# Rotary multi-head attention block followed by a routed mixture-of-experts feed-forward

A Trainium2 kernel in raw Bass, and a series of changes to it. Each change is traced through the code, then its result is given.

The attention part handles eight batches with one program per engine, a prologue for batch 0, a hardware loop over the middle batches and an epilogue. In each batch the tensor engine makes score tiles in the two halves of `ps_s`, the vector engine takes their maxima, the scalar engine exponentiates transposed scores from the three banks of `ps_ring`, and GpSimd adds pairs of probabilities and turns the sine terms. The next batch is normalised, transposed, projected and rotated during the sixteen head steps of the current one and the step after them, and the output product of a batch runs at the start of the next. Every hand-over is a semaphore, mostly a `Counter` whose threshold is `b * self.per + k`. The experts part then routes rows of `x1` through shared and selected experts in the same style.

## The inputs

The reference program's inputs, by name, type and shape:

~~~text
L0_attn_x: float32 [8, 512, 512]
L0_attn_w_attn: float32 [512, 576]
L0_attn_w_out: float32 [512, 512]
L0_ffn_router_w: float32 [512, 8]
L0_ffn_gate_w: float32 [8, 512, 512]
L0_ffn_up_w: float32 [8, 512, 512]
L0_ffn_down_w: float32 [8, 512, 512]
L0_ffn_shared_gate_w: float32 [512, 512]
L0_ffn_shared_up_w: float32 [512, 512]
L0_ffn_shared_down_w: float32 [512, 512]
~~~

## The kernel

This version passes the check below. Parts that the changes do not touch are left out, as marked.

~~~python
import concourse.bass as bass
from concourse import mybir
from contextlib import ExitStack
F32 = mybir.dt.float32
F32R = mybir.dt.float32r
BF16 = mybir.dt.bfloat16
I32 = mybir.dt.int32
U32 = mybir.dt.uint32
ALU = mybir.AluOpType
ACT = mybir.ActivationFunctionType
AX = mybir.AxisListType
P = 128
B, T, D = 8, 512, 512
H, HD = 16, 32
KC = D // P
TT = T // P
GH = P // HD
G = H // GH
NQ = 1 + G
QKV = NQ * P
SCALE = HD ** -0.5
EPS = 1e-5
SROWS = 3 * HD + 1
HALF_SWAP = [(i + HD // 2) % HD for i in range(HD)]
def static_zero(b):
    return isinstance(b, int) and b == 0
class Counter:
    def __init__(self, sem, per):
        self.sem, self.per = sem, per
    def wait(self, eng, b, k):
        v = b * self.per + k
        if not isinstance(v, int) or v > 0:
            eng.wait_ge(self.sem, v)
RING = 3
C_FIRST = 2
USES = {"C": range(C_FIRST, C_FIRST + TT), "T": range(H * KC)}
PER_BANK = {s: [sum(u % RING == k for u in r) for k in range(RING)] for s, r in USES.items()}
A_USES = KC + NQ
C_TILE = 2 * GH
C_STEP = 2
def ring_bank(stage, u):
    return USES[stage][u] % RING
def ring_count(stage, b, u, bank=None):
    k = ring_bank(stage, u) if bank is None else bank
    here = sum(v % RING == k for v in USES[stage][:u + 1])
    if stage == "C":
        return (b + 1) * PER_BANK["T"][k] + b * PER_BANK["C"][k] + here
    return b * (PER_BANK["T"][k] + PER_BANK["C"][k]) + here
def ring_wait(eng, sems, stage, b, u):
    eng.wait_ge(sems[ring_bank(stage, u)], ring_count(stage, b, u))
def ring_take(eng, free, stage, b, u):
    n = ring_count(stage, b, u) - 1
    if not isinstance(n, int) or n > 0:
        eng.wait_ge(free[ring_bank(stage, u)], n)
def ring_wait_all(eng, sems, stage, b, u):
    for k in range(RING):
        eng.wait_ge(sems[k], ring_count(stage, b, u, k))
def terms(pairs):
    two = [(a, c) for (a, _), (c, _) in pairs] + [(l, c) for (_, l), (c, _) in pairs] + \
          [(a, m) for (a, _), (_, m) in pairs]
    return [(a, c, n == 0, n == len(two) - 1) for n, (a, c) in enumerate(two)]
def products(pe, out, pairs):
    for a, c, start, stop in terms(pairs):
        last = pe.matmul(out, a, c, start=start, stop=stop)
    return last
def attention(nc, x, w_attn, w_out, rope, q_dram, x1):
    with ExitStack() as ctx:
        def sb(name, shape, dt=F32):
            return ctx.enter_context(nc.sbuf_tensor(name, shape, dt))
        def sem(name):
            return ctx.enter_context(nc.semaphore(name))
# ... lines 72 to 80 left out
        xT_hi = sb("xT_hi", [P, KC, T], F32R)
        xT_lo = sb("xT_lo", [P, KC, T], F32R)
        stats = sb("stats", [P, TT, 6])
        mv = sb("mv", [P, TT, 2])
        vareps = sb("vareps", [P, TT])
        rstd = sb("rstd", [P, TT])
        q_raw = sb("q_raw", [P, T])
        q_rot = sb("q_rot", [P, 2, T])
        q_swap = sb("q_swap", [P, T])
        q_hi = sb("q_hi", [P, 2, T], F32R)
        q_lo = sb("q_lo", [P, 2, T], F32R)
        q_stack = sb("q_stack", [SROWS, H, T], F32R)
        k_stack = sb("k_stack", [SROWS, T], F32R)
# ... lines 94 to 101 left out
        ps_s = ctx.enter_context(nc.psum_tensor("ps_s", [P, 2, T], F32))
        ps_ring = ctx.enter_context(nc.psum_tensor("ps_ring", [P, RING, 512], F32))
        ps_o = ctx.enter_context(nc.psum_tensor("ps_o", [P, T], F32))
        ps_sum = ctx.enter_context(nc.psum_tensor("ps_sum", [P, T], F32))
        ps_x = ctx.enter_context(nc.psum_tensor("ps_x", [P, 512], F32))
        RAW = (H + 2) * HD
# ... lines 108 to 111 left out
        raw_q_in, raw_o_in, rope_in = sem("raw_q_in"), sem("raw_o_in"), sem("rope_in")
        const_ok, ones_ok = sem("const_ok"), sem("ones_ok")
        w_hi_ok, w_lo_ok = sem("w_hi_ok"), sem("w_lo_ok")
        x_in = Counter(sem("x_in"), 16)
        ln_stats = Counter(sem("ln_stats"), 2 * TT + 1)
        ln_rstd = Counter(sem("ln_rstd"), 1)
        ln_done = Counter(sem("ln_done"), TT)
        a_full = Counter(sem("a_full"), A_USES)
        a_free = Counter(sem("a_free"), A_USES)
        full = [sem(f"ring_full{k}") for k in range(RING)]
        free = [sem(f"ring_free{k}") for k in range(RING)]
        xt_hi = Counter(sem("xt_hi"), KC)
        raw_ok = Counter(sem("raw_ok"), NQ)
# ... lines 125 to 147 left out
        def batches(eng, batch):
            batch(0, True, False)
            with eng.Fori(1, B - 1) as b:
                batch(b, False, False)
            batch(B - 1, False, True)
        KV = NQ - 1
        XT_SLOT = 2 * GH
        def projected(s):
            return s - (XT_SLOT + 2)
        def slot_stored(eng, b, p):
            q_out[p % 2].wait(eng, b, 32 * (p // 2))
        @block.sync
        def _(sp):
            def load_x(b):
                a_full.wait(sp, b - 1, KC)
                sp.dma_start(xa[:, :, :], x[bass.ds(b, 1), :, :].rearrange("b (t p) d -> p (b t) d", p=P)) \
                    .then_inc(x_in.sem, 16)
            def load_residual(b, t):
                x1_out[t % 2].wait(sp, b, 16 * (t // 2))
                sp.dma_start(xres[:, t % 2, :], x[bass.ds(b, 1), t * P:(t + 1) * P, :]
                             .rearrange("b p d -> (b p) d")).then_inc(xr_in[t % 2].sem, 16)
            def store_x1(b, t):
                ring_wait(sp, free, "C", b, t)
                sp.dma_start(x1[bass.ds(b * T + t * P, P), :],
                             xres[:, t % 2, :]).then_inc(x1_out[t % 2].sem, 16)
                if t + 2 < TT:
                    load_residual(b, t + 2)
            def stack(b, g):
                for part, ok, i in ((q_hi, hi_ok, 0), (q_lo, lo_ok, 1)):
                    ok.wait(sp, b, g + 1)
                    sp.dma_start(q_dram[bass.ds(b, 1), g, i, :, :].rearrange("b p t -> (b p) t"),
                                 part[:, g % 2, :].bitcast(F32)).then_inc(q_out[g % 2].sem, 16)
                q_out[g % 2].wait(sp, b, 32 * (g // 2 + 1))
                for r, i in enumerate((0, 1, 0)):
                    sp.dma_start(q_stack[r * HD:(r + 1) * HD, g * GH:(g + 1) * GH, :].bitcast(F32),
                                 q_dram[bass.ds(b, 1), g, i, :, :]
                                 .rearrange("b (j d) t -> d (b j) t", j=GH)).then_inc(q_in[g].sem, 16)
            def shift(b, g):
                x_free.wait(sp, b, 1 + g + 1)
                sp.dma_start(q_stack[SROWS - 1:SROWS, g * GH:(g + 1) * GH, :].bitcast(F32),
                             neg_max.bitcast(F32)).then_inc(shift_in.sem, 16)
            def batch(b, first, last):
                if not last:
                    load_x(b + 1)
                if not first:
                    load_residual(b - 1, 0)
                    load_residual(b - 1, 1)
                    store_x1(b - 1, 0)
                shift(b, 0)
                if not first:
                    for t in range(1, TT):
                        store_x1(b - 1, t)
                for g in range(1, G):
                    shift(b, g)
                if not last:
                    for g in range(G):
                        stack(b + 1, g)
            sp.dma_start(raw_q, w_attn.rearrange("(c p) n -> p c n", p=P)).then_inc(raw_q_in, 16)
            sp.dma_start(xa[:, :, :], x[0, :, :].rearrange("(t p) d -> p t d", p=P)).then_inc(x_in.sem, 16)
            sp.dma_start(cos_sin[:, :, :], rope).then_inc(rope_in, 16)
            sp.dma_start(raw_o, w_out.rearrange("(c p) n -> p c n", p=P)).then_inc(raw_o_in, 16)
            for g in range(G):
                stack(0, g)
            batches(sp, batch)
            load_residual(B - 1, 0)
            load_residual(B - 1, 1)
            for t in range(TT):
                store_x1(B - 1, t)
            for k in range(2):
                x1_out[k].wait(sp, B, 0)
        @block.gpsimd
        def _(pool):
            pool.memset(ident[:, :], 0.0).then_inc(const_ok, 1)
            pool.wait_ge(const_ok, 1)
            pool.affine_select(out=ident[:, :], in_=ident[:, :], compare_op=ALU.not_equal, fill=1.0,
                               base=0, pattern=[[-1, P]], channel_multiplier=1).then_inc(const_ok, 1)
            pool.memset(ones[:, :], 1.0).then_inc(const_ok, 1)
            pool.memset(exponent[:, :], -0.5).then_inc(const_ok, 1)
            def rstd_of(b):
                ln_stats.wait(pool, b, 2 * TT + 1)
                ln_done.wait(pool, b, 0)
                pool.tensor_tensor(rstd[:, :], vareps[:, :], exponent[:, :], ALU.pow).then_inc(ln_rstd.sem, 1)
            def sines(b, p):
                swap_ok.wait(pool, b, p + 1)
                pool.tensor_tensor(q_swap[:, :], q_swap[:, :], cos_sin[:, 1, :],
                                   ALU.mult).then_inc(sin_ok.sem, 1)
            def add_pairs(b, h):
                slot, j = h % (2 * GH), h % GH
                sum_done.wait(pool, b, h // GH)
                for k in range(2):
                    ring_wait_all(pool, free, "T", b, h * KC + 2 * k + 1)
                    pool.tensor_tensor(psums[:, j, k, :], probs[:, slot, 2 * k, :], probs[:, slot, 2 * k + 1, :],
                                       ALU.add).then_inc(pair_ok.sem, 1)
            def batch(b, first, last):
                for s in range(H):
                    p = projected(s - 1)
                    if 0 <= p < NQ and not last:
                        sines(b + 1, p)
                    add_pairs(b, s)
                    if s == GH - 1 and not last:
                        rstd_of(b + 1)
            pool.wait_ge(const_ok, 4)
            rstd_of(0)
            pool.wait_ge(rope_in, 16)
            for p in range(NQ):
                sines(0, p)
            batches(pool, batch)
        @block.scalar
        def _(act):
            def copy(out, in_, scale=1.0):
                return act.activation(out, in_, ACT.Copy, scale=scale)
            act.wait_ge(raw_q_in, 16)
            copy(wq_hi[:, :, 0:D], raw_q[:, :, 0:D]).then_inc(w_hi_ok, 1)
            for r in range(3):
                copy(wq_hi[:, :, D + r * HD:D + (r + 1) * HD], raw_q[:, :, D:D + HD]).then_inc(w_hi_ok, 1)
            copy(wq_hi[:, :, D + 3 * HD:QKV], raw_q[:, :, D + HD:D + 2 * HD]).then_inc(w_hi_ok, 1)
            act.wait_ge(raw_o_in, 16)
            copy(wo_hi[:, :, :], raw_o).then_inc(w_hi_ok, 1)
            def transposed(b, c):
                a_full.wait(act, b, c + 1)
                copy(xT_hi[:, c, :], ps_s[:, c % 2, :]).then_inc(xt_hi.sem, 1)
            def raw(b, p):
                a_full.wait(act, b, KC + p + 1)
                if p == 0:
                    shift_in.wait(act, b, 0)
                swap_ok.wait(act, b, p)
                copy(q_raw[:, :], ps_s[:, (KC + p) % 2, :]).then_inc(raw_ok.sem, 1)
            def high(b, p, first):
                rot_ok.wait(act, b, p + 1)
                slot_stored(act, b, p)
                lo_ok.wait(act, b, max(0, p - 1))
                if not first:
                    ring_wait(act, full, "T", b - 1, min((p + 1) * GH, H) * KC - 1)
                if p == KV:
                    copy(k_stack[0:2 * HD, :], q_rot[0:2 * HD, p % 2, :]).then_inc(k_ok.sem, 1)
                    copy(q_hi[2 * HD:3 * HD, p % 2, :], q_rot[2 * HD:3 * HD, p % 2, :]).then_inc(hi_ok.sem, 1)
                else:
                    copy(q_hi[:, p % 2, :], q_rot[:, p % 2, :]).then_inc(hi_ok.sem, 1)
            def output(b, g, last):
                if g == 0 and not last:
                    a_full.wait(act, b + 1, A_USES)
                o_ok.wait(act, b, g + 1)
                copy(xT_hi[:, g, :], o_all[:, g, :]).then_inc(oT_hi.sem, 1)
            def values(b):
                x_full.wait(act, b, 1)
                pv_done.wait(act, b, 0)
                copy(val[:, :, :], ps_x[:, :].rearrange("p (t d) -> p t d", d=P)[:, :, 3 * HD:P]).then_inc(x_free.sem, 1)
            def shifts(b, g):
                x_full.wait(act, b, 1 + g + 1)
                shift_in.wait(act, b, 16 * g)
                copy(neg_max, ps_x[0:GH * TT, 0:P], scale=-1.0).then_inc(x_free.sem, 1)
            def exps(b, h, first, chunks):
                if not (first and h < 2 * GH) and h % GH == 0 and chunks[0] == 0:
                    pv_done.wait(act, b, (h // GH - 1) * KC)
                    pair_ok.wait(act, b, (h // GH - 1) * GH * 2)
                for c in chunks:
                    u = h * KC + c
                    ring_wait(act, full, "T", b, u)
                    act.activation(probs[:, h % (2 * GH), c, :], ps_ring[:, ring_bank("T", u), :], ACT.Exp,
                                   scale=SCALE).then_inc(free[ring_bank("T", u)], 1)
            def batch(b, first, last):
                shifts(b, 0)
                for s in range(H + 1):
                    p = projected(s - 1)
                    if 0 <= p < NQ and not last:
                        raw(b + 1, p)
                    if s < H:
                        exps(b, s, first, (0, 1))
                    if s % GH == 0 and s // GH + 1 < G:
                        shifts(b, s // GH + 1)
                    if 0 <= p - 1 < NQ and not last:
                        high(b + 1, p - 1, False)
                    if s < H:
                        exps(b, s, first, (2, 3))
                    if XT_SLOT <= s < XT_SLOT + 2 and not last:
                        for k in range(2):
                            transposed(b + 1, 2 * (s - XT_SLOT) + k)
                if not last:
                    values(b + 1)
                for g in range(G):
                    output(b, g, last)
# ... lines 329 to 339 left out
        def _(dve):
            def minus(out, a, b):
                return dve.tensor_tensor(out, a, b.bitcast(F32), ALU.subtract)
            def normalise_stats(b):
                x_in.wait(dve, b, 16)
                for t in range(TT):
                    dve.bn_stats(stats[:, t, :], xa[:, t, :]).then_inc(ln_stats.sem, 1)
                ln_stats.wait(dve, b, TT)
                dve.memset(mark[:, :], 0.0)
                for t in range(TT):
                    dve.bn_aggr(mv[:, t, :], stats[:, t, :]).then_inc(ln_stats.sem, 1)
                ln_stats.wait(dve, b, 2 * TT)
                dve.tensor_scalar(vareps[:, :], mv[:, :, 1], EPS, None, ALU.add).then_inc(ln_stats.sem, 1)
            def normalise(b, t):
                if t == 0:
                    ln_rstd.wait(dve, b, 1)
                dve.tensor_scalar(xa[:, t, :], xa[:, t, :], mv[:, t, 0:1], rstd[:, t:t + 1],
                                  ALU.subtract, ALU.mult).then_inc(ln_done.sem, 1)
            dve.memset(k_stack[SROWS - 1:SROWS, :].bitcast(F32), 1.0).then_inc(ones_ok, 1)
            normalise_stats(0)
            for t in range(TT):
                normalise(0, t)
            dve.wait_ge(w_hi_ok, 6)
            minus(wq_lo[:, :, 0:D], raw_q[:, :, 0:D], wq_hi[:, :, 0:D]).then_inc(w_lo_ok, 1)
            for r in range(3):
                cols = slice(D + r * HD, D + (r + 1) * HD)
                minus(wq_lo[:, :, cols], raw_q[:, :, D:D + HD], wq_hi[:, :, cols]).then_inc(w_lo_ok, 1)
            minus(wq_lo[:, :, D + 3 * HD:QKV], raw_q[:, :, D + HD:D + 2 * HD],
                  wq_hi[:, :, D + 3 * HD:QKV]).then_inc(w_lo_ok, 1)
            minus(wo_lo[:, :, :], raw_o, wo_hi[:, :, :]).then_inc(w_lo_ok, 1)
            dve.wait_ge(rope_in, 16)
            def transposed(b, c):
                xt_hi.wait(dve, b, c + 1)
                minus(xT_lo[:, c, :], ps_s[:, c % 2, :], xT_hi[:, c, :]).then_inc(a_free.sem, 1)
            def swap(b, p):
                rot_ok.wait(dve, b, p)
                raw_ok.wait(dve, b, p + 1)
                dve.tensor_tensor(q_rot[:, p % 2, :], ps_s[:, (KC + p) % 2, :], cos_sin[:, 0, :],
                                  ALU.mult).then_inc(a_free.sem, 1)
                dve.stream_shuffle(q_swap[:, :], q_raw[:, :], HALF_SWAP).then_inc(swap_ok.sem, 1)
            def rotate(b, p):
                a_free.wait(dve, b, KC + p + 1)
                sin_ok.wait(dve, b, p + 1)
                dve.tensor_tensor(q_rot[:, p % 2, :], q_rot[:, p % 2, :], q_swap[:, :],
                                  ALU.add).then_inc(rot_ok.sem, 1)
            def low(b, p):
                hi_ok.wait(dve, b, p + 1)
                if p == KV:
                    minus(k_stack[2 * HD:3 * HD, :], q_rot[2 * HD:3 * HD, p % 2, :],
                          q_hi[2 * HD:3 * HD, p % 2, :]).then_inc(lo_ok.sem, 1)
                else:
                    minus(q_lo[:, p % 2, :], q_rot[:, p % 2, :], q_hi[:, p % 2, :]).then_inc(lo_ok.sem, 1)
            def output(b, g):
                oT_hi.wait(dve, b, g + 1)
                minus(xT_lo[:, g, :], o_all[:, g, :], xT_hi[:, g, :]).then_inc(oT_lo.sem, 1)
            def residual(b, t):
                xr_in[t % 2].wait(dve, b, 16 * (t // 2 + 1))
                ring_wait(dve, full, "C", b, t)
                dve.tensor_tensor(xres[:, t % 2, :], ps_ring[:, ring_bank("C", t), :], xres[:, t % 2, :],
                                  ALU.add).then_inc(free[ring_bank("C", t)], 1)
            def due_residual(b, n):
                t, rest = divmod(n - 1 - C_TILE, KC * 3 // C_STEP)
                if rest == 0 and 1 <= t <= TT:
                    residual(b, t - 1)
            def maximum(b, n):
                s_full.wait(dve, b, n + 1)
                dve.tensor_reduce(maxes[:, n:n + 1], ps_s[:, n % 2, :], AX.X, ALU.max).then_inc(s_free.sem, 1)
            def reciprocal(b, g, q):
                if q == 0:
                    oT_hi.wait(dve, b, 0)
                    sum_done.wait(dve, b, g + 1)
                cols = slice(q * P, (q + 1) * P)
                dve.reciprocal(o_all[:, g, cols], ps_sum[:, cols]).then_inc(rec_ok.sem, 1)
            def weigh(b, g):
                rec_ok.wait(dve, b, (g + 1) * TT)
                pv_done.wait(dve, b, (g + 1) * KC)
                dve.tensor_tensor(o_all[:, g, :], ps_o[:, :], o_all[:, g, :], ALU.mult).then_inc(o_ok.sem, 1)
            def batch(b, first, last):
                for n in range(2 * GH * TT):
                    maximum(b, n)
                    if not first:
                        if n < TT:
                            reciprocal(b - 1, G - 1, n)
                        if n == TT:
                            weigh(b - 1, G - 1)
                        if TT < n <= TT + G:
                            output(b - 1, n - TT - 1)
                        due_residual(b - 1, n)
                for s in range(H + 1):
                    g, j, p = s // GH, s % GH, projected(s - 1)
                    for t in range(TT):
                        if g < 2:
                            maximum(b, ((g + 2) * GH + j) * TT + t)
                        if s == 0 and not first:
                            due_residual(b - 1, 2 * GH * TT + t)
                    if 0 <= p - 1 < NQ and not last:
                        rotate(b + 1, p - 1)
                    if 0 <= p < NQ and not last:
                        swap(b + 1, p)
                    if XT_SLOT <= s < XT_SLOT + 2 and not last:
                        for k in range(2):
                            transposed(b + 1, 2 * (s - XT_SLOT) + k)
                    if 1 <= g < G and j >= 2:
                        for k in range(2):
                            reciprocal(b, g - 1, 2 * (j - 2) + k)
                    if 0 <= p - 1 < NQ and not last:
                        low(b + 1, p - 1)
                    if 1 <= g < G and j == 3:
                        weigh(b, g - 1)
                    if s == GH - 1 and not last:
                        normalise_stats(b + 1)
                    if g == 1 and not last:
                        normalise(b + 1, j)
            for c in range(KC):
                transposed(0, c)
            for p in range(NQ + 1):
                if p >= 1:
                    rotate(0, p - 1)
                if p < NQ:
                    swap(0, p)
                if p >= 1:
                    low(0, p - 1)
            batches(dve, batch)
            for q in range(TT):
                reciprocal(B - 1, G - 1, q)
            weigh(B - 1, G - 1)
            for g in range(G):
                output(B - 1, g)
            for t in range(TT):
                residual(B - 1, t)
        @block.tensor
        def _(pe):
            pe.wait_ge(const_ok, 4)
            pe.wait_ge(ones_ok, 1)
            def take(b, u, first):
                if u >= 2:
                    a_free.wait(pe, b, u - 1)
                elif not first:
                    s_free.wait(pe, b, 0)
            def transposes(b, c, first):
                if c == 0:
                    ln_done.wait(pe, b, TT)
                take(b, c, first)
                for t in range(TT):
# ... lines 484 to 486 left out
            def projection(p):
                cols = slice(p * P, (p + 1) * P)
                return terms([((wq_hi[:, c, cols], wq_lo[:, c, cols]), (xT_hi[:, c, :], xT_lo[:, c, :]))
                              for c in range(KC)])
# ... lines 491 to 501 left out
            def values(b):
                raw_ok.wait(pe, b, NQ)
                x_free.wait(pe, b, 0)
                for t in range(TT):
                    last = pe.transpose(ps_x[:, t * P:(t + 1) * P], q_raw[:, t * P:(t + 1) * P], ident[:, :])
                last.then_inc(x_full.sem, 1)
            def out_products(b, t, part, parts):
                if part == 0:
                    if t == 0:
                        oT_lo.wait(pe, b, G)
                    ring_take(pe, free, "C", b, t)
                rows = slice(t * P, (t + 1) * P)
# ... lines 514 to 518 left out
                if part == parts - 1:
                    last.then_inc(full[ring_bank("C", t)], 1)
            def scores(b, n):
                h, t = n // TT, n % TT
# ... lines 523 to 531 left out
                pe.matmul(ps_s[:, n % 2, :], q_stack[0:3 * HD, h, t * P:(t + 1) * P],
                          k_stack[0:3 * HD, :], start=True, stop=True).then_inc(s_full.sem, 1)
            def max_rows(b, g):
                s_free.wait(pe, b, (g + 1) * GH * TT)
                x_free.wait(pe, b, 1 + g)
                cols = slice(g * GH * TT, (g + 1) * GH * TT)
                pe.transpose(ps_x[0:GH * TT, 0:P], maxes[:, cols], ident[:, :]).then_inc(x_full.sem, 1)
            def scores_by_key(b, h, c):
                if h % GH == 0 and c == 0:
                    shift_in.wait(pe, b, 16 * (h // GH + 1))
                u = h * KC + c
                ring_take(pe, free, "T", b, u)
                pe.matmul(ps_ring[:, ring_bank("T", u), :], k_stack[:, c * P:(c + 1) * P], q_stack[:, h, :],
                          start=True, stop=True).then_inc(full[ring_bank("T", u)], 1)
            def weighted(b, g, c):
                if c == 0:
                    ring_wait_all(pe, free, "T", b, (g + 1) * GH * KC - 1)
                    x_free.wait(pe, b, 1)
                    o_ok.wait(pe, b, g)
                for j in range(GH):
                    last = pe.matmul(ps_o[j * HD:(j + 1) * HD, :], val[:, c, :],
                                     probs[:, (g * GH + j) % (2 * GH), c, :], start=c == 0, stop=c == KC - 1)
                last.then_inc(pv_done.sem, 1)
            def sums(b, g):
                pair_ok.wait(pe, b, (g + 1) * GH * 2)
                rec_ok.wait(pe, b, g * TT)
                for k in range(2):
                    for j in range(GH):
                        last = pe.matmul(ps_sum[j * HD:(j + 1) * HD, :], ones[:, :], psums[:, j, k, :],
                                         start=k == 0, stop=k == 1)
                last.then_inc(sum_done.sem, 1)
            def batch(b, first, last):
                for n in range(2 * GH * TT):
                    scores(b, n)
                    if n == GH * TT + 1:
                        max_rows(b, 0)
                    if n >= C_TILE and not first:
                        parts = len(projection(0)) // C_STEP
                        out_products(b - 1, (n - C_TILE) // parts, (n - C_TILE) % parts, parts)
                for s in range(H + 1):
                    g, j, p = s // GH, s % GH, projected(s)
                    if s == H:
                        for c in range(KC):
                            weighted(b, G - 1, c)
                        if not last:
                            values(b + 1)
                        sums(b, G - 1)
                        break
                    for c in range(KC):
                        if g < 2:
                            scores(b, ((g + 2) * GH + j) * TT + c)
                        if g >= 1 and j == 3 and c == 0:
                            weighted(b, g - 1, j)
                        scores_by_key(b, s, c)
                        if j == 0 and g + 1 < G and c == 1:
                            max_rows(b, g + 1)
                        if g >= 1 and j == 1 and c == 2:
                            sums(b, g - 1)
                        if g >= 1 and j in (1, 2) and c == 1 or g >= 1 and j == 0 and c == 3:
                            weighted(b, g - 1, j)
                        if XT_SLOT <= s < XT_SLOT + 2 and c % 2 == 1 and not last:
                            transposes(b + 1, 2 * (s - XT_SLOT) + c // 2, False)
                        if 0 <= p < NQ and not last:
                            project(b + 1, p, c, KC)
# ... lines 596 to 612 left out
E, F = 8, 512
NT = B * T // P
ET = NT + E
RING4 = 4
REGION = B * T + P
NULL_ROW = E * REGION
SORTED_ROWS = NULL_ROW + P
ROW = 2 * D + 16
MATS = 3
EULER = 2.718281828459045
def experts(nc, x1, w_router, w_gate, w_up, w_down, ws_gate, ws_up, ws_down, rows, out):
    with ExitStack() as ctx:
        def sb(name, shape, dt=F32):
            return ctx.enter_context(nc.sbuf_tensor(name, shape, dt))
        def ps(name, cols=512):
            return ctx.enter_context(nc.psum_tensor(name, [P, 512], F32))
        def sem(name):
            return ctx.enter_context(nc.semaphore(name))
# ... lines 631 to 685 left out
        EID, ODD, FIRST, BASE, FETCH, TMP = range(6)
# ... lines 687 to 691 left out
            ps(f"ps_{n}") for n in ("g", "u", "xt", "ht", "y", "l", "k"))
        raw_in, fetched = sem("raw_in"), sem("fetched")
        wr_in, wr_ok = sem("wr_in"), sem("wr_ok")
        cst, cst_v = sem("cst"), sem("cst_v")
        sh_hi, sh_lo = sem("sh_hi"), sem("sh_lo")
        e_hi, e_lo = sem("e_hi"), sem("e_lo")
        xt_in = [Counter(sem(f"xt_in{k}"), 16) for k in range(RING4)]
        row_io = [Counter(sem(f"row_io{k}"), 16) for k in range(RING4)]
        row_in = [Counter(sem(f"row_in{k}"), 16) for k in range(RING4)]
        y_io = [Counter(sem(f"y_io{k}"), 16) for k in range(RING4)]
        stat_ok = Counter(sem("stat_ok"), 3)
        inv_ok = Counter(sem("inv_ok"), 1)
        xn_ok = Counter(sem("xn_ok"), 1)
# ... lines 705 to 727 left out
        def ring_dma(eng, counters, t, k, done):
            v = (t - k) * (16 // RING4) + 16 * done
            if not isinstance(v, int) or v > 0:
                eng.wait_ge(counters[k].sem, v)
        @block.sync
        def _(sp):
            for m, w in enumerate((ws_gate, ws_up, ws_down)):
                sp.dma_start(raw[:, m, :, :], w.rearrange("(c p) n -> p c n", p=P)).then_inc(raw_in, 16)
            sp.dma_start(wr[:, :, :], w_router.rearrange("(c p) n -> p c n", p=P)).then_inc(wr_in, 16)
            def load_x(t, k, first, last):
                if not isinstance(t, int) or t >= RING4:
                    y_ok.wait(sp, t, 1 - RING4)
                sp.dma_start(xt[:, k, :], x1[bass.ds(t * P, P), :]).then_inc(xt_in[k].sem, 16)
            def load_row(t, k, first, last):
                j = t - NT
                at = sp.value_load(tab[0:1, BASE, bass.ds(j, 1)], min_val=0, max_val=NULL_ROW)
                y_ok.wait(sp, t, 1 - RING4)
                sp.dma_start(row[:, k, :], rows[bass.ds(at, P), :]).then_inc(row_in[k].sem, 16)
            for k in range(RING4):
                load_x(k, k, False, False)
            sp.wait_ge(sh_lo, MATS)
            for m, w in enumerate((w_gate, w_up, w_down)):
                sp.dma_start(raw[:, m, :, :], w[0, :, :].rearrange("(c p) n -> p c n", p=P)).then_inc(raw_in, 16)
            with sp.Fori(1, NT // RING4) as i:
                for k in range(RING4):
                    load_x(i * RING4 + k, k, False, False)
            sp.wait_ge(table_ok, 1)
            for k in range(RING4):
                sp.wait_ge(row_io[k].sem, 16 * (NT // RING4))
            sp.wait_ge(fill_io, 16 * (E + 1))
            tiles(sp, NT, ET, load_row)
        @block.gpsimd
        def _(pool):
# ... lines 761 to 772 left out
            pool.iota(first_wins[:, :], [[-1, E]], base=E, channel_multiplier=0,
                      allow_small_or_imprecise_dtypes=True).then_inc(cst, 1)
            pool.iota(region[:, :], [[REGION, E]], base=0, channel_multiplier=0,
                      allow_small_or_imprecise_dtypes=True).then_inc(cst, 1)
            pool.iota(token[:, :], [[0, 1]], base=0, channel_multiplier=1,
                      allow_small_or_imprecise_dtypes=True).then_inc(cst, 1)
            pool.iota(lane[:, :], [[0, 1]], base=0, channel_multiplier=1,
                      allow_small_or_imprecise_dtypes=True).then_inc(cst, 1)
            pool.iota(steps128[:, :, :], [[0, E], [P, NT]], base=0, channel_multiplier=0,
                      allow_small_or_imprecise_dtypes=True).then_inc(cst, 1)
            pool.iota(tile_no[:, :, :], [[1, ET], [0, E]], base=0, channel_multiplier=0,
                      allow_small_or_imprecise_dtypes=True).then_inc(cst, 1)
            pool.wait_ge(cst, 15)
            pool.iota(filler[:, 2 * D:2 * D + 1], [[0, 1]], base=B * T, channel_multiplier=1,
                      allow_small_or_imprecise_dtypes=True).then_inc(cst, 1)
            pool.wait_ge(cst, 16)
            def norm_power(t, k):
                stat_ok.wait(pool, t, 3)
                pool.tensor_tensor(inv_std[:, k:k + 1], var_eps[:, k:k + 1], minus_half[:, :],
                                   ALU.pow).then_inc(inv_ok.sem, 1)
            PIECE = MATS * KC * F // (NT // RING4)
# ... lines 794 to 796 left out
            def piece(i):
# ... lines 798 to 800 left out
                pool.tensor_tensor(lo_flat[:, cols], raw_flat[:, cols], hi_flat[:, cols].bitcast(F32),
                                   ALU.subtract).then_inc(e_lo, 1)
            def shared_step(t, k, first, last):
                route.wait(pool, t, 6)
# ... lines 805 to 844 left out
            def expert_step(t, k, first, last):
# ... lines 846 to 848 left out
                with pool.If(new > 0):
# ... lines 850 to 852 left out
                    for m in range(MATS):
# ... lines 854 to 859 left out
                        pool.wait_ge(e_hi, NT // RING4 + e * MATS + m + 1)
                        pool.tensor_tensor(lo, src, hi.bitcast(F32), ALU.subtract).then_inc(e_lo, 1)
                    pool.wait_ge(e_lo, NT // RING4 + (e + 1) * MATS)
                    pool.tensor_tensor(mark_p[:, RING4 + 1:], euler[:, :], euler[:, :], ALU.add)
# ... lines 864 to 869 left out
            def deliver(t, k):
# ... lines 871 to 873 left out
                pool.indirect_dma_start(out=out, out_offset=bass.IndirectOffsetOnAxis(ap=target[:, k:k + 1], axis=0),
                                        in_=y_out[:, k, :], in_offset=None, bounds_check=B * T - 1,
                                        oob_is_err=False).then_inc(y_io[k].sem, 16)
            tiles(pool, NT, ET, expert_step)
            deliver(NT + ET - 1, RING4 - 1)
# ... lines 879 to 882 left out
        def _(act):
            def copy(out_, in_):
                return act.activation(out_, in_, ACT.Copy)
            for m in range(MATS):
                act.wait_ge(raw_in, 16 * MATS)
                copy(w_hi[:, 1, m, :, :], raw[:, m, :, :]).then_inc(sh_hi, 1)
            act.wait_ge(wr_in, 16)
            copy(wr_hi[:, :, :], wr[:, :, :]).then_inc(wr_ok, 1)
            def high_x(t):
                x_full.wait(act, t, 1)
                copy(x_hi[:, :, :], ps_xt[:, :].rearrange("p (c t) -> p c t", t=P)).then_inc(xhi_ok.sem, 1)
            def high_h(t):
                h_full.wait(act, t, 1)
                y_full.wait(act, t, 0)
                copy(h_hi[:, :, :], ps_ht[:, :].rearrange("p (c t) -> p c t", t=P)).then_inc(hhi_ok.sem, 1)
            def step(t, k, first, last):
                g_full.wait(act, t, 1)
                hid_ok.wait(act, t, 0)
                act.activation(silu[:, :], ps_g[:, :], ACT.Silu).then_inc(silu_ok.sem, 1)
                if not first:
                    high_h(t - 1)
                if not last:
                    high_x(t + 1)
            for t0, n in ((0, NT), (NT, ET)):
                high_x(t0)
                tiles(act, t0, n, step)
                high_h(t0 + n - 1)
        @block.vector
        def _(dve):
            def minus(o, a, b):
                return dve.tensor_tensor(o, a, b.bitcast(F32), ALU.subtract)
            dve.memset(chosen_so_far[:, :], 0.0).then_inc(cst_v, 1)
            def stats_of(t, k):
# ... lines 916 to 921 left out
                dve.tensor_scalar(var_eps[:, k:k + 1], mean_var[:, k, 1:2], EPS, None, ALU.add) \
                    .then_inc(stat_ok.sem, 1)
            def normalise(t, k):
                inv_ok.wait(dve, t, 1)
                dve.tensor_scalar(xn[:, k, :], xt[:, k, :], mean_var[:, k, 0:1], inv_std[:, k:k + 1],
                                  ALU.subtract, ALU.mult).then_inc(xn_ok.sem, 1)
            def low_x(t):
                xhi_ok.wait(dve, t, 1)
                minus(x_lo[:, :, :], ps_xt[:, :].rearrange("p (c t) -> p c t", t=P),
                      x_hi[:, :, :]).then_inc(xlo_ok.sem, 1)
            def low_h(t):
                hhi_ok.wait(dve, t, 1)
                minus(h_lo[:, :, :], ps_ht[:, :].rearrange("p (c t) -> p c t", t=P),
                      h_hi[:, :, :]).then_inc(hlo_ok.sem, 1)
            def hidden(t):
                silu_ok.wait(dve, t, 1)
                u_full.wait(dve, t, 1)
                h_full.wait(dve, t, 0)
                dve.tensor_tensor(hid[:, :], ps_u[:, :], silu[:, :], ALU.mult).then_inc(hid_ok.sem, 1)
            def choose(t):
                l_full.wait(dve, t, 1)
# ... lines 943 to 946 left out
                dve.scalar_tensor_tensor(rank_of[:, :], logits[:, :], top[:, 0:1], first_wins[:, :],
                                         ALU.is_equal, ALU.mult).then_inc(route.sem, 1)
                route.wait(dve, t, 3)
                dve.tensor_reduce(winner[:, :], rank_of[:, :], AX.X, ALU.max).then_inc(route.sem, 1)
                route.wait(dve, t, 4)
                placed.wait(dve, t, 0)
                dve.tensor_scalar(chosen[:, :], rank_of[:, :], winner[:, 0:1], None, ALU.is_equal) \
                    .then_inc(route.sem, 1)
                dve.tensor_scalar(minus_top[:, :], top[:, :], -1.0, None, ALU.mult).then_inc(route.sem, 1)
            def scale(t, k):
                exp_ok.wait(dve, t, 1)
                dve.tensor_scalar(denom[:, :], exp_minus[:, :], 1.0, None, ALU.add).then_inc(score_ok.sem, 1)
                score_ok.wait(dve, t, 1)
                dve.reciprocal(score[:, :], denom[:, :]).then_inc(score_ok.sem, 1)
                score_ok.wait(dve, t, 2)
                ring_dma(dve, row_io, t, k, 0)
# ... lines 963 to 965 left out
                dve.tensor_scalar(row[:, k, 2 * D:ROW], filler[:, 2 * D:ROW], 0.0, token[:, 0:1],
                                  ALU.mult, ALU.add).then_inc(xs_ok.sem, 1)
            def put(t, k):
                k_full.wait(dve, t, 1)
                dve.tensor_tensor(place[:, :], ps_k[:, 0:E], region[:, :], ALU.add).then_inc(placed.sem, 1)
                placed.wait(dve, t, 1)
                dve.tensor_tensor(place1[:, :], place[:, :], chosen[:, :], ALU.mult).then_inc(placed.sem, 1)
                placed.wait(dve, t, 2)
                dve.tensor_reduce(place_sum[:, :], place1[:, :], AX.X, ALU.add).then_inc(placed.sem, 1)
# ... lines 975 to 1015 left out
            def link(ins):
                ins.then_inc(table, 1)
                n_table[0] += 1
                dve.wait_ge(table, n_table[0])
# ... lines 1020 to 1095 left out
            def up(t, s):
                hid_ok.wait(pe, t, 0)
                products(pe, ps_u[:, :], [((x_hi[:, c, :], x_lo[:, c, :]), weights(1, c, s))
                                          for c in range(KC)]).then_inc(u_full.sem, 1)
# ... lines 1100 to 1162 left out
_INS = ['L0_attn_x', 'L0_attn_w_attn', 'L0_attn_w_out', 'L0_ffn_router_w', 'L0_ffn_gate_w', 'L0_ffn_up_w',
        'L0_ffn_down_w', 'L0_ffn_shared_gate_w', 'L0_ffn_shared_up_w', 'L0_ffn_shared_down_w']
def kernel(**inputs):
# ... lines 1166 to 1170 left out
    for name in _INS:
        a = _np.ascontiguousarray(inputs[name])
        arrays[f"in_{name}_dram"] = a
        args.append(nc.dram_tensor(f"in_{name}_dram", a.shape, mybir.dt.from_np(a.dtype), kind="ExternalInput").ap())
    arrays["rope"] = rope_table()
    rope = nc.dram_tensor("rope", arrays["rope"].shape, F32, kind="ExternalInput").ap()
    q_dram = nc.dram_tensor("q_dram", (B, G, 2, P, T), F32, kind="Internal").ap()
    x1 = nc.dram_tensor("x1_dram", (B * T, D), F32, kind="Internal").ap()
    rows = nc.dram_tensor("rows_dram", (SORTED_ROWS, ROW), F32, kind="Internal").ap()
    out = nc.dram_tensor("out_0_dram", (B * T, D), F32, kind="ExternalOutput").ap()
# ... lines 1181 to 1186 left out
~~~

## The check

Each version is built for the chip and then run in the instruction-level simulator with its race detector on. The run must end, and the outputs must be finite and agree with the reference within bounds. A version can fail by a data race (a PSUM bank conflict among them), a semaphore race, a deadlock, NaN or inf, wrong values, a read of memory that it has not written, or a refusal by the build. The simulator fills memory that was never written with NaN and refuses most reads of bytes that still belong to an earlier tile.

## Change 1, to the kernel above

~~~diff
--- before.py
+++ after.py
@@ -172,12 +172,18 @@
                              xres[:, t % 2, :]).then_inc(x1_out[t % 2].sem, 16)
                 if t + 2 < TT:
                     load_residual(b, t + 2)
-            def stack(b, g):
+            def stack(b, g, first):
                 for part, ok, i in ((q_hi, hi_ok, 0), (q_lo, lo_ok, 1)):
                     ok.wait(sp, b, g + 1)
                     sp.dma_start(q_dram[bass.ds(b, 1), g, i, :, :].rearrange("b p t -> (b p) t"),
                                  part[:, g % 2, :].bitcast(F32)).then_inc(q_out[g % 2].sem, 16)
-                q_out[g % 2].wait(sp, b, 32 * (g // 2 + 1))
+                last = (g + 1) * GH * KC - 1
+                stored, used = q_out[g % 2].per * b + 32 * (g // 2 + 1), ring_count("T", b - 1, last)
+                if not isinstance(b, int):
+                    stored, used = sp.snap(stored), sp.snap(used)
+                if not first:
+                    sp.wait_ge(full[ring_bank("T", last)], used)
+                sp.wait_ge(q_out[g % 2].sem, stored)
                 for r, i in enumerate((0, 1, 0)):
                     sp.dma_start(q_stack[r * HD:(r + 1) * HD, g * GH:(g + 1) * GH, :].bitcast(F32),
                                  q_dram[bass.ds(b, 1), g, i, :, :]
@@ -201,13 +207,13 @@
                     shift(b, g)
                 if not last:
                     for g in range(G):
-                        stack(b + 1, g)
+                        stack(b + 1, g, False)
             sp.dma_start(raw_q, w_attn.rearrange("(c p) n -> p c n", p=P)).then_inc(raw_q_in, 16)
             sp.dma_start(xa[:, :, :], x[0, :, :].rearrange("(t p) d -> p t d", p=P)).then_inc(x_in.sem, 16)
             sp.dma_start(cos_sin[:, :, :], rope).then_inc(rope_in, 16)
             sp.dma_start(raw_o, w_out.rearrange("(c p) n -> p c n", p=P)).then_inc(raw_o_in, 16)
             for g in range(G):
-                stack(0, g)
+                stack(0, g, True)
             batches(sp, batch)
             load_residual(B - 1, 0)
             load_residual(B - 1, 1)
@@ -244,7 +250,7 @@
                     if 0 <= p < NQ and not last:
                         sines(b + 1, p)
                     add_pairs(b, s)
-                    if s == GH - 1 and not last:
+                    if s == GH and not last:
                         rstd_of(b + 1)
             pool.wait_ge(const_ok, 4)
             rstd_of(0)
@@ -276,9 +282,9 @@
                 rot_ok.wait(act, b, p + 1)
                 slot_stored(act, b, p)
                 lo_ok.wait(act, b, max(0, p - 1))
-                if not first:
-                    ring_wait(act, full, "T", b - 1, min((p + 1) * GH, H) * KC - 1)
                 if p == KV:
+                    if not first:
+                        ring_wait(act, full, "T", b - 1, H * KC - 1)
                     copy(k_stack[0:2 * HD, :], q_rot[0:2 * HD, p % 2, :]).then_inc(k_ok.sem, 1)
                     copy(q_hi[2 * HD:3 * HD, p % 2, :], q_rot[2 * HD:3 * HD, p % 2, :]).then_inc(hi_ok.sem, 1)
                 else:
@@ -372,7 +378,6 @@
                 xt_hi.wait(dve, b, c + 1)
                 minus(xT_lo[:, c, :], ps_s[:, c % 2, :], xT_hi[:, c, :]).then_inc(a_free.sem, 1)
             def swap(b, p):
-                rot_ok.wait(dve, b, p)
                 raw_ok.wait(dve, b, p + 1)
                 dve.tensor_tensor(q_rot[:, p % 2, :], ps_s[:, (KC + p) % 2, :], cos_sin[:, 0, :],
                                   ALU.mult).then_inc(a_free.sem, 1)
~~~

The change moves the guard on rewriting `q_stack` from `high` to a `full` wait in `stack`, runs `rstd_of` one step later, at `s == GH`, and drops the `rot_ok` wait from `swap`. Two things are to be checked: whether `stack` rewrites each `q_stack` group only after `scores_by_key` has read it, and whether `ln_rstd` can rise without needing work queued behind the vector engine's wait on it.

`stack(b, g)` sets `last = (g + 1) * GH * KC - 1`, which is 15, 31, 47 or 63, and waits on `full` for that use in batch `b - 1`. `scores_by_key` raises `full` from its own matmul, and the Trainium skill's page TensorE: Matmul & The Clock Gate has matmuls complete in program order. Its 16 reads of the group are done, and the `scores` reads stand earlier in the same queue, so the `q_stack` rewrite is ordered.

At `s == GH` Pool first runs `add_pairs(b, 4)`, which waits for `sums(b, 0)`, issued at step 5, `c == 2`, behind `scores(b, 54)`. That tile needs the half of `ps_s` read by `maximum(b, 52)`, a call behind Vector's `ln_rstd` wait at step 4: a circle.

The prologue comes earlier. At `p = 1`, `rotate(0, 0)` reads `q_swap` and `swap(0, 1)` rewrites it with `stream_shuffle`. Its remaining wait is `raw_ok` at 2, released through `swap_ok` at 1, which the first shuffle raised before `rotate` ran. No semaphore ties the rewrite to that read. On a chip a whole multiply separates the two in a strict FIFO queue; the check's ordering rule is broken all the same.

Verdict: it fails with a data race.

Result: the version failed with a data race.

~~~text
RaceCondition: Single-core race (core 0)
WRITE(q_swap) without proper synchronization with prior op READ(q_swap) which is DVE instruction #28, but this WRITE is only synchronized with DVE instructions through #27.
Prior Instruction I-1831 : DVE TensorTensor wait:S[sin_ok]>=1 out=[dt.float32@q_rot_set:[[1024, 128], [1, 512]]] in=[dt.float32@q_rot_set:[[1024, 128], [1, 512]], dt.float32@q_swap_set:[[512, 128], [1, 512]]] op=AluOpType.add  update:S[rot_ok]++1
Current Instruction I-1834 : DVE StreamShuffle out=[dt.float32@q_swap_set:[[512, 128], [1, 512]]] in=[dt.float32@q_raw_set:[[512, 128], [1, 512]]] mask=(16, 17, 18, 19, 20, 21, 22, 23, 24, 25, 26, 27, 28, 29, 30, 31, 0, 1, 2, 3, 4, 5, 6, 7, 8, 9, 10, 11, 12, 13, 14, 15)  update:S[swap_ok]++1
~~~

## Change 2, to the kernel above

~~~diff
--- before.py
+++ after.py
@@ -406,7 +406,7 @@
                 dve.tensor_reduce(maxes[:, n:n + 1], ps_s[:, n % 2, :], AX.X, ALU.max).then_inc(s_free.sem, 1)
             def reciprocal(b, g, q):
                 if q == 0:
-                    oT_hi.wait(dve, b, 0)
+                    oT_lo.wait(dve, b, 0)
                     sum_done.wait(dve, b, g + 1)
                 cols = slice(q * P, (q + 1) * P)
                 dve.reciprocal(o_all[:, g, cols], ps_sum[:, cols]).then_inc(rec_ok.sem, 1)
@@ -418,12 +418,6 @@
                 for n in range(2 * GH * TT):
                     maximum(b, n)
                     if not first:
-                        if n < TT:
-                            reciprocal(b - 1, G - 1, n)
-                        if n == TT:
-                            weigh(b - 1, G - 1)
-                        if TT < n <= TT + G:
-                            output(b - 1, n - TT - 1)
                         due_residual(b - 1, n)
                 for s in range(H + 1):
                     g, j, p = s // GH, s % GH, projected(s - 1)
@@ -432,6 +426,11 @@
                             maximum(b, ((g + 2) * GH + j) * TT + t)
                         if s == 0 and not first:
                             due_residual(b - 1, 2 * GH * TT + t)
+                    if 1 <= g < G and 1 <= j <= 2:
+                        for k in range(2):
+                            reciprocal(b, g - 1, 2 * (j - 1) + k)
+                    if 1 <= g < G and j == 3:
+                        weigh(b, g - 1)
                     if 0 <= p - 1 < NQ and not last:
                         rotate(b + 1, p - 1)
                     if 0 <= p < NQ and not last:
~~~

The change makes `reciprocal` wait on `oT_lo`, removes the `reciprocal`, `weigh` and `output` calls from the vector batch's first loop, and adds `reciprocal` and `weigh` calls before `rotate` in its second. Two things are to be checked: whether group `G - 1` of every batch still reaches `output` so that `oT_lo` advances, and whether `rec_ok` and `o_ok` count each group's work exactly once.

The second loop serves `g - 1` from 0 to 2, and the calls after `batches` serve batch `B - 1` only. The removed lines were the sole calls for group 3 and the sole `output` calls in every other batch. `out_products(0, ...)` would wait for 4 increments of `oT_lo` that no line issues before the end of `batches`. That wait lies in batch 1, though.

In batch 0 the old calls at `j >= 2` and `j == 3` still stand below the new ones. For group 0 the new reciprocals take `q` 0 and 1 at step 5 and 2 and 3 at step 6; the old ones take 0 and 1 at step 6 and 2 and 3 at step 7. `rec_ok` rises 8 times where `weigh` expects 4, and `o_ok` rises twice.

At step 7 the new `weigh(b, 0)` writes all of `o_all[:, 0, :]`. The old `reciprocal(b, 0, 2)` follows with no wait, since only `q == 0` waits, and writes columns 256 to 383 over it. No semaphore separates these writes. The old `weigh` would also multiply columns 0 to 255 by `ps_o` a second time.

Verdict: it fails with a data race.

Result: the version failed with a data race.

~~~text
RaceCondition: Single-core race (core 0)
WRITE(o_all) without proper synchronization with prior op WRITE(o_all) which is DVE instruction #129, but this WRITE is only synchronized with DVE instructions through #126.
Prior Instruction I-2015 : DVE TensorTensor wait:S[pv_done]>=4 out=[dt.float32@o_all_set:[[2048, 128], [1, 512]]] in=[dt.float32@ps_o_set:[[512, 128], [1, 512]], dt.float32@o_all_set:[[2048, 128], [1, 512]]] op=AluOpType.mult  update:S[o_ok]++1
Current Instruction I-2016 : DVE Reciprocal out=[dt.float32@o_all_set+256:[[2048, 128], [1, 128]]] in=[dt.float32@ps_sum_set+256:[[512, 128], [1, 128]]]  update:S[rec_ok]++1
~~~

## Change 3, to the kernel above

~~~diff
--- before.py
+++ after.py
@@ -573,9 +573,10 @@
                     if s == H:
                         for c in range(KC):
                             weighted(b, G - 1, c)
+                            if c == 1:
+                                sums(b, G - 1)
                         if not last:
                             values(b + 1)
-                        sums(b, G - 1)
                         break
                     for c in range(KC):
                         if g < 2:
@@ -585,7 +586,7 @@
                         scores_by_key(b, s, c)
                         if j == 0 and g + 1 < G and c == 1:
                             max_rows(b, g + 1)
-                        if g >= 1 and j == 1 and c == 2:
+                        if g >= 1 and j == 0 and c == 3:
                             sums(b, g - 1)
                         if g >= 1 and j in (1, 2) and c == 1 or g >= 1 and j == 0 and c == 3:
                             weighted(b, g - 1, j)
@@ -695,6 +696,9 @@
         cst, cst_v = sem("cst"), sem("cst_v")
         sh_hi, sh_lo = sem("sh_hi"), sem("sh_lo")
         e_hi, e_lo = sem("e_hi"), sem("e_lo")
+        marked = sem("marked")
+        n_hi = sem("n_hi")
+        n_lo = sem("n_lo")
         xt_in = [Counter(sem(f"xt_in{k}"), 16) for k in range(RING4)]
         row_io = [Counter(sem(f"row_io{k}"), 16) for k in range(RING4)]
         row_in = [Counter(sem(f"row_in{k}"), 16) for k in range(RING4)]
~~~

The change issues `sums` earlier on the tensor engine, at `j == 0`, `c == 3` for most groups and between `weighted` calls for the last, and declares three semaphores that the diff does not use. Two things are to be checked: whether `pair_ok` can reach the count `sums` needs without later tensor work, and whether `ps_sum` is overwritten only after `reciprocal` has read the previous group.

`sums(b, g)` waits for `(g + 1) * GH * 2` increments of `pair_ok`, 2 per head. Group 0 needs 8, from heads 0 to 3, whose `exps` end with use 15, issued by `scores_by_key` at step 3; `sums` now stands at step 4. Group 3 needs use 63 from step 15 and stands at step `H`. `add_pairs` also waits for `sum_done` of the group before, four steps back or at step `H` of the batch before. From step 11 Pool runs `sines(b + 1, p)` first, fed by the projection of tensor step `p + 10`. All of it precedes the wait.

`sums(b, g)` waits `rec_ok.wait(pe, b, g * TT)`, so the four `reciprocal` calls of each earlier group have read `ps_sum`. Those for group `g - 1` run at Vector steps `4g + 2` and `4g + 3`, fed by `sums` at step `4g`; the next rewrite is at `4g + 4`.

At `s == H`, `sums` falls inside the open `weighted` group. `ps_o` and `ps_sum` are one 2 KiB bank each, and the Trainium skill's page PSUM — Partial Sum Buffer limits a first matmul's clearing to its own bank. The new semaphores have no waiter.

Verdict: it passes the check.

Result: the version passed the check.
